# Two-layer graph message passing with edge coefficients, layer norm and gating

A Trainium2 kernel in raw Bass, and a series of changes to it. Each change is traced through the code, then its result is given.

Each layer walks blocks of 3200 edges with two buffers that alternate from block to block, over 128 partitions and 25 positions `g`. The Pool engine gathers most source rows into `xs` by indirect DMA; the remaining positions in `PICKED` are fetched by the tensor engine, whose `pick_rows` multiplies one-hot tiles from the scalar engine with a split table into the ring `psN`, and `select` on the vector engine reduces them. `outer` multiplies `xs` by the coefficients `coef` into `z`, and `sum_block` multiplies `z` with a one-hot of relative destinations into `psM`. The scalar engine copies these sums, the tensor engine transposes them into `psT` and forms `psR`, and `add_run` adds `psR` into `nodeT`, with further windows handled in `window`. Counting semaphores such as `picked`, `cand`, `z`, `mm`, `acc` and `free` order the engines.

## The inputs

The reference program's inputs, by name, type and shape:

~~~text
x: float32 [12500, 16]
src: int32 [400000]
dst: int32 [400000]
edge_attr_16: float32 [400000, 16]
edge_type_8: int32 [400000]
L0_gnn_W_e: float32 [16, 256]
L0_gnn_b_e: float32 [256]
L0_gnn_bias: float32 [16]
L1_gnn_edge_emb: float32 [8, 256]
L1_gnn_w_ih: float32 [48, 16]
L1_gnn_w_hh: float32 [48, 16]
L1_gnn_b_ih: float32 [48]
L1_gnn_b_hh: float32 [48]
~~~

## The kernel

This version passes the check below. Parts that the changes do not touch are left out, as marked.

~~~python
import concourse.bass as bass
from concourse import mybir
P = 128
F = 16
K2 = F * F
ALU = mybir.AluOpType
ACT = mybir.ActivationFunctionType
AX = mybir.AxisListType
F32 = mybir.dt.float32
F32R = mybir.dt.float32r
I32 = mybir.dt.int32
U16 = mybir.dt.uint16
BF16 = mybir.dt.bfloat16
G = 25
START = [0, 8, 15, G]
NS = len(START) - 1
LN_AT = (0, 12, 34, 56, 78, 98)
N_LN = len(LN_AT) - 1
PICKED = [4, 5, 6, 7, 13, 14, 21, 22, 23, 24, 20]
H = ((10, 10), (11, 10))
HM = max(max(h) for h in H)
SCUT = [[[sum(p < START[j] for p in PICKED[:h]) for j in range(NS + 1)] for h in hs] for hs in H]
HCUT = [[(0, 5, h) for h in hs] for hs in H]
NH = 2
TURN = (10, 12)
RING = 4
FILL = (8, 8)
WARM = 10
FIRST_S = (8, 8)
S_AT, T_AT, R_AT = (4, 1), (5, 3), (6, 5)
GATHERED = [[[[g for g in range(START[j], START[j + 1]) if g not in PICKED[:h]] for j in range(NS)] for h in hs] for hs in H]
assert all(2 * n % RING == 0 and n >= max(hs) for n, hs in zip(TURN, H))
HALF_1 = 5
MADE_0 = (H[0][0], HALF_1)
FIRST_GATHERED = [[[g for g in range(START[j], START[j + 1]) if g not in PICKED[m:h[0]]] for j in range(NS)] for m, h in zip(MADE_0, H)]
FIRST_PAIRS = [(5, 6), (6, 8), (8, 10)] + ([(10, 11)] if H[1][0] == 11 else [])
assert all(c[1] == HALF_1 for c in HCUT[1])
SUMMED = [(0, 4), (4, 6), (6, 10), (10, 11)]
assert all(PICKED[t] == PICKED[a] + t - a for a, b in SUMMED for t in range(a, b))
PAIRS = [[[(t, min(t + 2, h)) for t in range(0, h, 2)] for h in hs] for hs in H]
AFTER_OWN = ([{3: 0, 5: 1, 6: 2, 7: 3, 8: 4, 12: 5, 13: 6}] * 2, [{5: 0, 6: 1, 9: 2, 10: 3, 11: 4, 12: 5}] * 2)
AFTER_SUMS = (10, 7)
AFTER_LAST = ([{1: 8, 2: 9}] * 2, [{1: 6, 2: 7, 3: 8, 4: 9}, {1: 7, 2: 8, 3: 9, 4: 10}])
SUB = 4
GPAD = -(-G // SUB) * SUB
WN = 32
TC, NG = 5, 20
CHUNKS = (0, 1, 4, 2, 3)
PER_ROW = 98
ROW_MUL, ROW_SHIFT = 2675, 17
NG_MUL, NG_SHIFT = 205, 12
NG_LAST = PER_ROW - (TC - 1) * NG
assert 0 < NG_LAST <= NG and NG_LAST % 2 == 0 and CHUNKS[0] != TC - 1 != CHUNKS[-1] and all(n * NG_MUL >> NG_SHIFT == n // NG for n in range(PER_ROW))
BLK = P * G
LOG_WN = 5
ROW = 8
N_WIN = SUB
SUB_OF = [g % SUB for g in range(G)]
SUB_COLS = [SUB_OF.count(s) for s in range(SUB)]
COLUMN = [sum(SUB_COLS[:SUB_OF[g]]) + SUB_OF[:g].count(SUB_OF[g]) for g in range(G)]
FIRST_POS = [min(g for g in range(G) if SUB_OF[g] == s) for s in range(SUB)]
LAST_POS = [max(g for g in range(G) if SUB_OF[g] == s) for s in range(SUB)]
def build(nc, x, src, src_pick, dst, dst_rows_in, ea, etype, W_e, b_e, bias, A_t, w_ihT, w_hhT, b_ih, b_hh, out):
    N, NB = x.shape[0], src.shape[0]
    T = A_t.shape[0] // F
    assert NB % 2 == 1 and NB <= P and T * F == P
    R = P
    C = PER_ROW
    assert C == LN_AT[-1] and C * R >= N
    assert all((b - a - 1) * (F + 1) + P <= 512 for a, b in zip(LN_AT, LN_AT[1:]))
    ZW = K2 + 1 + F
    ZS = ZW + 1
    NPAD = N + P
    assert NPAD >= C * R
    N_MAX = (N - 1) // WN + 1
    AGG1 = 32
    ROWS1 = AGG1 + F
    FULL, LEFT = divmod(N, PER_ROW)
    assert FULL == P - 1 and 0 < LEFT < PER_ROW and (N // 2) * ROW_MUL < 2 ** 24
    assert all((n // 2) * ROW_MUL >> ROW_SHIFT == n // PER_ROW for n in range(N))
    GB = 7
    GC, GW = 4 * F, P
    n_gate = C // (2 * GB)
    N_HT = -(-C // 4)
    HT_OF = [int(g % 5 in (1, 3)) for g in range(N_HT)]
    OUT = ((0, 3), (3, 5), (5, 7))
    EARLY = OUT[1][1]
    assert OUT[-1][1] == n_gate
    assert (GB - 1) * GC + GW <= 512 and n_gate * 2 * GB == C
    PB = 512
    ROW_SHARE = (0, 5, 10, 2 * GB)
    ROWS_AHEAD = 3
    assert ROWS_AHEAD * 2 * GB * P <= G * ZS and 2 * GB * P <= BLK and R == P
    h_dram = nc.dram_tensor("h_rows", [C * R, F], F32, kind="Internal").ap()
    span_dram = nc.dram_tensor("block_span", [NB, ROW], I32, kind="Internal").ap()
    mod_dram = nc.dram_tensor("src_mod_rows", [NB, HM * P], U16, kind="Internal").ap()
    grp_dram = nc.dram_tensor("src_grp", [NB, P * HM], I32, kind="Internal").ap()
    from contextlib import ExitStack
    with ExitStack() as ctx:
        def sb(name, shape, dt=F32):
            return ctx.enter_context(nc.sbuf_tensor(name, shape, dt))[tuple(slice(None) for _ in shape)]
        def ps(name, shape):
            return ctx.enter_context(nc.psum_tensor(name, shape, F32))[tuple(slice(None) for _ in shape)]
        def sem(name):
            return ctx.enter_context(nc.semaphore(name))
# ... lines 106 to 110 left out
        HALF = [max(c[j + 1] - c[j] for cs in HCUT for c in cs) for j in range(NH)]
# ... lines 112 to 115 left out
        table_p = [sb(f"table_{n}", [P, PER_ROW * F], F32R) for n in ("hi", "lo")]
        neg_node = sb("neg_node", [P, TC])
        one = sb("one", [P, 1])
        zero = sb("zero", [P, 1])
        grp = [sb(f"grp{b}", [P, HM], I32) for b in range(2)]
        grp_hot = sb("grp_hot", [P, HM, NG])
        cand = sb("cand", [P, RING, F, NG])
        xs = [z[0][b][:, :, K2 + 1:ZW] for b in range(2)], [
            m[:, G * ZS - 2 - G * F:G * ZS - 2].rearrange("p (g f) -> p g f", f=F) for m in z_mem]
        idx = [sb(f"idx{b}", [P, G], I32) for b in range(2)]
        dstb = [sb(f"dstb{b}", [P, GPAD], I32) for b in range(2)]
        eab = [sb(f"eab{b}", [P, G, F]) for b in range(2)]
        typ = [sb(f"typ{b}", [P, G], I32) for b in range(2)]
# ... lines 129 to 150 left out
        ya, yb = (z_mem[1][0:R, k * C * F:(k + 1) * C * F].rearrange("r (c f) -> r c f", f=F) for k in range(2))
        rz = z_mem[1][0:R, 2 * C * F:4 * C * F].rearrange("r (c f) -> r c f", f=2 * F)
        h_pad = z_mem[1][0:R, 2 * C * F:4 * C * F].rearrange("r (c f) -> r c f", f=2 * F)
        st = [sb(f"st{k}", [R, C]) for k in range(4)]
        eps = sb("eps", [R, 1])
        w_sum = sb("w_sum", [P, 3])
        psM = ps("psM", [P, PB])
        psTR = ps("psTR", [P, PB])
        psT, psR = psTR[:, 0:3 * P], psTR[:, 3 * P:4 * P]
        psN = ps("psN", [P, RING, PB])
        psD = [ps(f"psD{b}", [P, PB]) for b in range(2)]
        coef = [[m[:, 0:G * F].rearrange("p (g n) -> p g n", n=F) for m in psD],
                [psD[0][:, b * G * T:(b + 1) * G * T].rearrange("p (g n) -> p g n", n=T) for b in range(2)]]
        rel = [psD[1 - b][:, PB - GPAD:PB] for b in range(2)]
        assert G * F <= PB - GPAD
        s_w = sem("s_w")
        s_zero = sem("s_zero")
        s_nz = sem("s_nz")
        s_n = sem("s_n")
        s_w0z = sem("s_w0z")
        s_const = sem("s_const")
# ... lines 172 to 208 left out
        s_tab = sem("s_tab")
        s_split = sem("s_split")
        s_first = sem("s_first")
        s_hi = sem("s_hi")
        s_loads = sem("s_loads")
        s_row = [sem(f"s_row_{e}") for e in ("dve", "act", "pool")]
        s_turn = sem("s_turn")
        s_done = sem("s_done")
        L = []
        for k in range(2):
            L.append(dict(
                idx=[sem(f"l{k}_idx{b}") for b in range(2)],
                inp=[sem(f"l{k}_in{b}") for b in range(2)],
                src=[[sem(f"l{k}_src{b}_{j}") for j in range(NH)] for b in range(2)],
                grp=[sem(f"l{k}_grp{b}") for b in range(2)],
                got=[[sem(f"l{k}_got{b}_{u}") for u in range(NS)] for b in range(2)],
                picked=sem(f"l{k}_picked"), pick_act=sem(f"l{k}_pick_act"),
                dist=sem(f"l{k}_dist"),
                cand=sem(f"l{k}_cand"),
# ... lines 228 to 234 left out
        def gates(g):
            j = g % 2 * 2
            return psN[0:R, j:j + 2, 0:GB * GC].rearrange("r j (c k) -> r j c k", k=GC)
        def ln_cols(g):
            return slice(LN_AT[g], LN_AT[g + 1])
        gate_rows = [z_mem[0][:, n * 2 * GB * P:(n + 1) * 2 * GB * P] for n in range(ROWS_AHEAD)] + [dst_mem[:, 0:2 * GB * P]]
        def rows_of_gate(g, n):
            c0, c1 = ROW_SHARE[n], ROW_SHARE[n + 1]
            to = gate_rows[g % len(gate_rows)][:, c0 * P:c1 * P].rearrange("p (c r) -> p c r", r=P)
            return to, nodeT[:, 0:C * P].rearrange("p (r c) -> p c r", c=C)[:, g * 2 * GB + c0:g * 2 * GB + c1, :]
        def gate_cols(g0, g1):
            return slice(g0 * 2 * GB, g1 * 2 * GB)
        def cols(t, c):
            return t[:, c:c + C * (R - 1) + 1:C]
        def rows_at(t, c0, c1):
            return t[0:2 * F, 0:C * R].rearrange("p (r c) -> p c r", c=C)[:, c0:c1, :]
        def chunk(t, c):
            g = NG if c < TC - 1 else NG_LAST
            return t[:, c * NG * F:(c * NG + g) * F].rearrange("p (f g) -> p f g", g=g)
        def table_parts(t, order):
            whole = (TC - 1) * NG * F
            return (t[:, 0:whole].rearrange(f"p (c {order}) -> p c f g", c=TC - 1, f=F),
                    t[:, whole:PER_ROW * F].rearrange(f"p ({order}) -> p f g", f=F))
# ... lines 258 to 264 left out
        def got_of(k, buf, j, r):
            return 16 * (len(GATHERED[k][buf][j]) * (r + 1) + (len(FIRST_GATHERED[k][j]) - len(GATHERED[k][0][j]) if buf == 0 else 0))
        def ahead(k, buf, r):
            return sum(H[k]) * r + buf * H[k][0]
        def picked_of(k, buf, r, n):
            return ahead(k, buf, r) + H[k][1] + n
        def cand_of(k, buf, r, n):
            return ahead(k, buf, r) + RING + n
# ... lines 273 to 281 left out
        def windows_of(eng, b):
            _, (n_win,) = nc.values_load_multi_w_load_instructions(
                span_row[0:1, bass.ds(b, 1), N_WIN:N_WIN + 1].rearrange("p a b -> p (a b)"), [eng.engine], min_val=0,
                max_val=N_MAX, skip_runtime_bounds_check_because="a count, worked out from the destinations")
            return n_win
        def counter(eng, name):
            at = eng.alloc_register(name)
            eng.reg_mov(at, 0)
            return at
        def for_each_window(eng, n_win, extra, body):
            with eng.Fori(1, n_win) as q:
                x = eng.snap(extra, min_val=0, max_val=NB * N_MAX)
                body(x, q)
                eng.reg_mov(extra, x + 1)
        block = ctx.enter_context(nc.Block())
        @block.sync
        def _(sp):
# ... lines 299 to 306 left out
            def load_idx(k, b, buf):
                sp.dma_start(idx[buf][:], src[bass.ds(b, 1), :].rearrange("a (p g) -> (a p) g", p=P)).then_inc(L[k]["idx"][buf], 16)
# ... lines 309 to 316 left out
            def load_half(k, b, buf, j):
                at = slice(HCUT[k][buf][j] * P, HCUT[k][buf][j + 1] * P)
                sp.dma_start(src_mod[buf][:, at], mod_dram[bass.ds(b, 1), at].rearrange("a n -> (a n)")
                             .partition_broadcast(P)).then_inc(L[k]["src"][buf][j], 16)
            def load_grp(k, b, buf):
                sp.dma_start(grp[buf][:], grp_dram[bass.ds(b, 1), :]
                             .rearrange("a (p t) -> (a p) t", p=P)).then_inc(L[k]["grp"][buf], 16)
# ... lines 324 to 327 left out
            def load_src(k, b, buf):
                for j in range(NH):
                    load_half(k, b, buf, j)
                load_grp(k, b, buf)
            def edge_loads(k):
                l = L[k]
                def more(b, buf, r):
# ... lines 335 to 342 left out
                    sp.wait_ge(l["rel"], b + 1)
                    sp.wait_ge(l["coef"], b + 1)
                    sp.sem_inc(s_loads)
                    load(k, b + 2, buf)
# ... lines 347 to 407 left out
            for n, qs in enumerate(OUT):
                sp.wait_ge(s_out, n + 1)
                store_nodes(out, yb, gate_cols(*qs), s_done)
            sp.wait_ge(s_done, 16 * (2 * len(OUT) + sum(gate_cols(*qs).start < LEFT for qs in OUT)))
        N_TAB = 48
        N_W = 11 * 16
        @block.gpsimd
        def _(pool):
            def gathers(k, table):
                l = L[k]
                def body(b, buf, r, first=False):
                    pool.wait_ge(l["idx"][buf], 16 * (r + 1))
                    pool.wait_ge(l["free"], b + 1)
                    pool.sem_inc(s_turn)
                    n = 0
                    for j in range(NS):
                        for g in (FIRST_GATHERED[k] if first else GATHERED[k][buf])[j]:
                            if not first:
                                if n in AFTER_OWN[k][buf]:
                                    pool.wait_ge(l["picked"], picked_of(k, buf, r, AFTER_OWN[k][buf][n] + 1))
                                    pool.sem_inc(s_turn)
                                if n in AFTER_LAST[k][buf]:
                                    pool.wait_ge(l["picked"], picked_of(k, 1 - buf, r - 1 + buf, AFTER_LAST[k][buf][n] + 1))
                                    pool.sem_inc(s_turn)
                                if n == AFTER_SUMS[k]:
                                    pool.wait_ge(l["mm"], b)
                                    pool.sem_inc(s_turn)
                            n += 1
                            pool.indirect_dma_start(
                                xs[k][buf][:, g, :], None, table,
                                bass.IndirectOffsetOnAxis(ap=idx[buf][:, g:g + 1], axis=0),
                            ).then_inc(l["got"][buf][j], 16)
                body(0, 0, 0, first=True)
                with pool.Fori(0, (NB - 1) // 2) as i:
                    body(2 * i + 1, 1, i)
                    body(2 * i + 2, 0, i + 1)
            pool.iota(col_i[:], [[1, P]], base=0, channel_multiplier=0).then_inc(s_const, 1)
            pool.memset(ident[:], 0.0).then_inc(s_const, 1)
            pool.wait_ge(s_const, 2)
            pool.affine_select(out=ident[:], in_=ident[:], compare_op=ALU.not_equal, fill=1.0, base=0,
                               pattern=[[-1, P]], channel_multiplier=1).then_inc(s_const, 1)
            pool.iota(chunk_node_i[:], [[P, TC]], base=0, channel_multiplier=1).then_inc(s_const, 1)
            gathers(0, x)
            for g in range(N_LN - 1):
                cs = ln_cols(g)
                pool.wait_ge(s_nm, g + 1)
                pool.tensor_tensor(yb[:, cs, :], ya[:, cs, :], h[:, cs, :], ALU.add).then_inc(s_nh, 1)
            for g in range(N_LN):
                cs = ln_cols(g)
# ... lines 457 to 461 left out
            def copy_rows(g):
                if g >= len(gate_rows):
                    pool.wait_ge(s_g, g - len(gate_rows) + 1)
                pool.tensor_copy(*rows_of_gate(g, 2)).then_inc(s_row[2], 1)
            pool.wait_ge(s_agg[1], 1)
# ... lines 467 to 477 left out
        def _(act):
            def evacuate(k):
                l = L[k]
                extra = counter(act, f"act_extra{k}")
                def sums_to_rows(tp, tS, w):
                    act.wait_ge(tp, w + 1)
                    if k == 0:
                        act.copy(sumT[:].rearrange("p a b -> p (a b)"), psT).then_inc(tS, 1)
                    else:
                        act.copy(sumT[:, 0, :], psT[:, 0:P]).then_inc(tS, 1)
                def pick_half(b, buf, r, j):
                    n, lo, hi = TC * (NH * b + j), HCUT[k][buf][j] * P, HCUT[k][buf][j + 1] * P
                    def distances(*turns):
                        for i in turns:
                            if i == 0 and isinstance(b, int) and b == 0:
                                act.wait_ge(s_first, 32)
                            elif i == 0:
                                act.wait_ge(l["src"][buf][j], 16 * (r + buf))
                            c = CHUNKS[i]
                            act.wait_ge(l["pick_act"], n + i)
                            act.activation(dist[(TC * j + i) % 2][:, 0:hi - lo], src_mod[buf][:, lo:hi],
                                           ACT.Abs, bias=neg_node[:, c:c + 1]).then_inc(l["dist"], 1)
                    def picks(*turns):
                        for i in turns:
                            if i == 0:
                                act.wait_ge(l["picked"], picked_of(k, 1 - buf, r - 1 + buf, HCUT[k][1 - buf][j + 1]))
                            act.wait_ge(l["dist"], n + i + 1)
                            act.activation(pick[j][:, CHUNKS[i], 0:hi - lo], dist[(TC * j + i) % 2][:, 0:hi - lo], ACT.Relu,
                                           bias=one[:, 0:1], scale=-1.0).then_inc(l["pick_act"], 1)
                    return distances, picks
                def whole_half(b, buf, r, j):
                    distances, picks = pick_half(b, buf, r, j)
                    for turns in ((0, 1), (2, 3), (4,)):
                        distances(*turns)
                        picks(*turns)
                def copy_coef(b, buf, r):
                    act.wait_ge(l["inp"][buf], 32 * (r + 1))
                    act.wait_ge(l["z"], NS * b)
                    act.wait_ge(l["match"], b)
                    act.copy(coef[0][buf], eab[buf][:]).then_inc(l["coef"], 1)
                def sums_to_sbuf(mS):
                    W = ZW if k == 0 else P
                    act.copy(sumS[:, 0:W], psM[:, 0:W]).then_inc(mS, 1)
                def first_sums(b):
                    act.wait_ge(l["mm"], b + 1)
                    sums_to_sbuf(l["mS"])
                def first_rows(b):
                    sums_to_rows(l["tp"], l["tS"], b)
                def sums_of_windows(n_win):
                    def window(x, q):
                        act.wait_ge(l["mm_x"], x + 2)
                        sums_to_sbuf(l["mS_x"])
                        sums_to_rows(l["tp_x"], l["tS_x"], x)
                    with act.If(n_win > 1):
                        for_each_window(act, n_win, extra, window)
                def begin():
                    if k == 0:
                        copy_coef(0, 0, 0)
                        whole_half(1, 1, 0, 0)
                    else:
                        whole_half(0, 0, 0, 1)
                def first_body():
                    if k == 1:
                        whole_half(1, 1, 0, 0)
                    whole_half(1, 1, 0, 1)
                    if k == 0:
                        copy_coef(1, 1, 0)
                        act.wait_ge(s_meta, 1)
                    whole_half(2, 0, 1, 0)
                    n_win = windows_of(act, 0)
                    first_sums(0)
                    first_rows(0)
                    if k == 0:
                        copy_coef(2, 0, 1)
                    sums_of_windows(n_win)
                def body(b, buf, r):
                    more1 = not (isinstance(b, int) and b + 1 >= NB)
                    more2 = not (isinstance(b, int) and b + 2 >= NB)
                    n_win = windows_of(act, b)
                    if k == 0:
                        if more1:
                            whole_half(b + 1, 1 - buf, r + buf, 1)
                        if more2:
                            distances, picks = pick_half(b + 2, buf, r + 1, 0)
                            distances(0, 1)
                        first_sums(b)
                        if more2:
                            picks(0, 1)
                        first_rows(b)
                        if more2:
                            copy_coef(b + 2, buf, r + 1)
                    else:
                        if more1:
                            distances, picks = pick_half(b + 1, 1 - buf, r + buf, 1)
                            distances(0, 1)
                            picks(0, 1)
                        first_sums(b)
                        if more1:
                            distances(2, 3)
                            picks(2, 3)
                        first_rows(b)
                        if more1:
                            distances(4)
                            picks(4)
                        if more2:
                            distances, picks = pick_half(b + 2, buf, r + 1, 0)
                            distances(0, 1)
                            picks(0, 1)
                    if more2:
                        distances(2, 3)
                        picks(2, 3)
                        distances(4)
                        picks(4)
                    sums_of_windows(n_win)
                return begin, lambda: for_each_block(act, first_body, body)
            def h_to_rows():
                for g in range(N_HT):
                    if HT_OF[g] == 0:
                        c0, c1 = 4 * g, min(4 * g + 4, C)
                        act.wait_ge(s_ht, g + 1)
                        act.copy(rows_at(nodeT, c0, c1), psN[0:2 * F, (g + 1) % 4, 0:(c1 - c0) * R].rearrange("p (c r) -> p c r", r=R)).then_inc(s_hc[0], 1)
            act.wait_ge(s_init, 1)
            load_table(act, x)
            act.wait_ge(s_zero, 1)
            act.copy(nodeT[:], zero[:, 0:1].to_broadcast([P, NPAD])).then_inc(s_nz, 1)
            act.wait_ge(s_tab, N_TAB)
            for rows, hi in zip(table_parts(table, "g f"), table_parts(table_p[0], "f g")):
                ins = act.copy(hi, rows)
            ins.then_inc(s_hi, 1)
            act.wait_ge(s_node, 1)
            begin, blocks_of = evacuate(0)
# ... lines 609 to 612 left out
            def roots(summed, n, cs, done):
                act.wait_ge(summed, n)
                act.activation(st[2][:, cs], st[1][:, cs], ACT.Sqrt, bias=eps[:, 0:1], scale=1.0 / F).then_inc(done, 1)
# ... lines 616 to 626 left out
            def squares(g):
                act.wait_ge(s_var1, g + 1)
                act.activation(ya[:, gate_cols(g, g + 1), :], yb[:, gate_cols(g, g + 1), :], ACT.Square).then_inc(s_sq1, 1)
# ... lines 630 to 634 left out
            def copy_rows(g):
                if g >= len(gate_rows):
                    act.wait_ge(s_g, g - len(gate_rows) + 1)
                act.copy(*rows_of_gate(g, 1)).then_inc(s_row[1], 1)
            act.wait_ge(s_agg[1], 1)
            for g in range(ROWS_AHEAD):
# ... lines 641 to 656 left out
        def _(pe):
            def sums(k):
                l = L[k]
                extra = counter(pe, f"pe_extra{k}")
                W = ZW if k == 0 else P
                def bank(buf, t):
                    return (TURN[k] * buf + t) % RING
                def pick_rows(b, buf, r, t):
                    j = max(j for j in range(NH) if HCUT[k][buf][j] <= t)
                    at = (t - HCUT[k][buf][j]) * P
                    if t >= RING:
                        pe.wait_ge(l["cand"], cand_of(k, buf, r, t - RING + 1))
                    else:
                        last = max(u for u in range(H[k][1 - buf]) if (u - t - TURN[k]) % RING == 0)
                        pe.wait_ge(l["cand"], cand_of(k, 1 - buf, r - 1 + buf, last + 1))
                    for i, c in enumerate(CHUNKS):
                        if at == 0:
                            pe.wait_ge(l["pick_act"], TC * (NH * b + j) + i + 2)
                        rows = psN[:, bank(buf, t), 0:NG * F].rearrange("p (f g) -> p f g", g=NG)
                        for part in range(2):
                            cells = chunk(table_p[part], c)
                            mm = pe.matmul(rows[:, :, 0:cells.shape[2]], pick[j][:, c, at:at + P], cells,
                                           start=(i == 0 and part == 0), stop=(i == TC - 1 and part == 1))
                    mm.then_inc(l["picked"], 1)
                def flush_transposes(tp):
                    if k == 0:
                        for c in range(2):
                            pe.transpose(psT[:, c * P:c * P + P], sumS[:, c * P:c * P + P], ident[:])
                        pe.transpose(psT[:, 2 * P:3 * P], sumS[:, 2 * P:3 * P], ident[:]).then_inc(tp, 1)
                    else:
                        pe.transpose(psT[:, 0:P], sumS[:, 0:P], ident[:]).then_inc(tp, 1)
                def flush_result(res):
                    if k == 0:
                        for c in range(2):
                            pe.matmul(psR[:, 0:P], W0[:, c, :], sumT[:, c, :], start=(c == 0), stop=False)
                        pe.matmul(psR[:, 0:P], W0[:, 2, :], sumT[:, 2, :], start=False, stop=True).then_inc(res, 1)
                    else:
                        pe.matmul(psR[:, 0:P], A1[:], sumT[:, 0, :], start=True, stop=True).then_inc(res, 1)
                def first_transposes(b):
                    pe.wait_ge(l["mS"], b + 1)
                    pe.wait_ge(l["acc"], SUB * b + 1)
                    flush_transposes(l["tp"])
                def first_result(b):
                    pe.wait_ge(l["tS"], b + 1)
                    flush_result(l["res"])
                def sum_block(buf, mm_done, steps_of=None):
                    for g in range(G):
                        s = SUB_OF[g]
                        if steps_of is not None and g in START:
                            pe.wait_ge(l["z"], NS * (steps_of + 1) + START.index(g) + 1)
                        mm = pe.matmul(psM[s * WN:(s + 1) * WN, 0:W], onehot[buf][:, g, :], z[k][buf][:, g, 0:W],
                                       start=(g == FIRST_POS[s]), stop=(g == LAST_POS[s]))
                    mm.then_inc(mm_done, 1)
                def keep_busy():
                    pe.wait_ge(l["cand"], cand_of(k, 0, (NB - 1) // 2, H[k][0]))
                    fill(FILL[k])
                def fill(n):
                    for i in range(n):
                        pe.matmul(psN[:, 0, 0:NG * F], table_p[0][:, i * P:(i + 1) * P], table_p[0][:, 0:NG * F], start=True, stop=True)
                def sums_of_windows(b, buf, n_win):
                    def window(x, q):
                        pe.wait_ge(l["match_x"], x + 1)
                        sum_block(buf, l["mm_x"])
                        pe.wait_ge(l["mS_x"], x + 1)
                        pe.wait_ge(l["acc"], SUB * b + SUB + 1)
                        pe.wait_ge(l["acc_x"], SUB * x + 1)
                        flush_transposes(l["tp_x"])
                        pe.wait_ge(l["tS_x"], x + 1)
                        flush_result(l["res_x"])
                        pe.wait_ge(l["acc_x"], SUB * x + SUB + 1)
                    with pe.If(n_win > 1):
                        for_each_window(pe, n_win, extra, window)
                    pe.sem_inc(l["free"], 1)
                def first_body():
# ... lines 731 to 737 left out
                    n_win = windows_of(pe, 0)
                    pe.wait_ge(l["match"], 1)
                    pe.wait_ge(l["z"], 2 * NS)
                    sum_block(0, l["mm"])
                    for t in range(FIRST_S[k], H[k][1]):
# ... lines 743 to 746 left out
                def body(b, buf, r):
                    more1 = not (isinstance(b, int) and b + 1 >= NB)
                    n_win = windows_of(pe, b)
                    if not more1:
                        keep_busy()
                    for t in range(H[k][1 - buf]):
                        if more1:
                            pick_rows(b + 1, 1 - buf, r + buf, t)
                        if t == S_AT[k]:
                            pe.wait_ge(l["match"], b + 1)
                            if more1:
                                pe.wait_ge(l["z"], NS * (b + 1) + NS)
                                sum_block(buf, l["mm"])
                            else:
                                sum_block(buf, l["mm"], b)
                        if t == T_AT[k]:
                            first_transposes(b)
                        if t == R_AT[k]:
                            first_result(b)
                            sums_of_windows(b, buf, n_win)
# ... lines 767 to 778 left out
            for g in range(N_HT):
                pe.wait_ge(s_hs, 1 + max(n for n in range(N_LN) if LN_AT[n] <= min(4 * g + 4, C) - 1))
                if g >= 4:
                    pe.wait_ge(s_hc[HT_OF[g - 4]], HT_OF[:g - 3].count(HT_OF[g - 4]))
                else:
                    pe.wait_ge(s_nm, (N_LN if g == 3 else g + 2))
                for c in range(4 * g, min(4 * g + 4, C)):
                    t = pe.transpose(psN[0:2 * F, (g + 1) % 4, (c - 4 * g) * R:(c - 4 * g + 1) * R],
                                     h_pad[:, c, :], ident[0:R, 0:R])
                t.then_inc(s_ht, 1)
            for n in range(2):
                pe.wait_ge(s_hc[n], HT_OF.count(n))
            sums(1)
            pe.wait_ge(s_agg[1], 1)
# ... lines 793 to 804 left out
        def _(dve):
            steps = [0]
            def step(ins):
                steps[0] += 1
                ins.then_inc(s_v, 1)
                dve.wait_ge(s_v, steps[0])
            def bc(t, n):
                return t.unsqueeze(2).to_broadcast([t.shape[0], t.shape[1], n])
# ... lines 813 to 822 left out
            def aggregate(k):
# ... lines 824 to 827 left out
                extra = counter(dve, f"dve_extra{k}")
                def add_run(res, acc, w, s):
                    if s == 0:
                        dve.wait_ge(res, w + 1)
                    dve.wait_ge(acc, SUB * w + s + 1)
                    v = nodeT[p0:p1, bass.ds(dve.snap(at[s], min_val=0, max_val=N - 1), WN)]
                    return dve.tensor_tensor(v, v, psR[p0:p1, s * WN:(s + 1) * WN], ALU.add).then_inc(acc, 1)
                def group_hot(b, buf, r):
                    if isinstance(b, int) and b == 0:
                        dve.wait_ge(s_first, 32)
                    else:
                        dve.wait_ge(l["grp"][buf], 16 * (r + buf))
                    dve.tensor_tensor(grp_hot[:, 0:H[k][buf], :], col_f[:, 0:NG].unsqueeze(1).to_broadcast([P, H[k][buf], NG]),
                                      bc(grp[buf][:, 0:H[k][buf]], NG), ALU.is_equal).then_inc(l["hot_g"], 1)
                def select(b, buf, r, t0, t1):
                    m, a = t1 - t0, (TURN[k] * buf + t0) % RING
                    g0, g1 = next(g for g in SUMMED if g[0] <= t0 < g[1])
                    dve.wait_ge(l["sel"], ahead(k, buf, r) + g0)
                    dve.wait_ge(l["hot_g"], b + 1)
                    dve.wait_ge(l["picked"], picked_of(k, buf, r, t1))
                    dve.tensor_tensor(
                        cand[:, t0 - g0:t1 - g0], psN[:, a:a + m, 0:NG * F].rearrange("p m (f g) -> p m f g", g=NG),
                        grp_hot[:, t0:t1, :].unsqueeze(2).to_broadcast([P, m, F, NG]), ALU.mult).then_inc(l["cand"], m)
                    if t1 == g1:
                        t0 = max(g0, MADE_0[k]) if isinstance(b, int) and b == 0 else g0
                        dve.wait_ge(l["cand"], cand_of(k, buf, r, t1))
                        dve.tensor_reduce(xs[k][buf][:, PICKED[t0]:PICKED[t1 - 1] + 1, :], cand[:, t0 - g0:t1 - g0],
                                          AX.X, ALU.add).then_inc(l["sel"], t1 - t0)
                def relative(b, buf, r):
                    dve.wait_ge(l["inp"][buf], 32 * (r + 1))
                    dve.tensor_tensor(rel[buf].rearrange("p (m s) -> p m s", s=SUB), dstb[buf][:].rearrange("p (m s) -> p m s", s=SUB),
                                      lo_f[:, bass.ds(b, 1), :].to_broadcast([P, GPAD // SUB, SUB]), ALU.subtract).then_inc(l["rel"], 1)
                def match(buf):
                    return dve.tensor_tensor(onehot[buf][:], col_f[:, 0:WN].unsqueeze(1).to_broadcast([P, G, WN]),
                                             bc(rel[buf][:, 0:G], WN), ALU.is_equal)
                def match_block(b, buf, r):
                    relative(b, buf, r)
                    if k == 1:
                        dve.tensor_tensor(coef[1][buf], col_f[:, 0:T].unsqueeze(1).to_broadcast([P, G, T]),
                                          bc(typ[buf], T), ALU.is_equal).then_inc(l["coef"], 1)
                    dve.wait_ge(l["rel"], b + 1)
                    match(buf).then_inc(l["match"], 1)
                def outer(b, buf, r, j):
                    cs, m = slice(START[j], START[j + 1]), START[j + 1] - START[j]
                    dve.wait_ge(l["got"][buf][j], got_of(k, buf, j, r))
                    dve.wait_ge(l["sel"], ahead(k, buf, r) + SCUT[k][buf][j + 1])
                    dve.wait_ge(l["coef"], b + 1)
                    dve.tensor_tensor(
                        z[k][buf][:, cs, 0:n * F].rearrange("p g (k i) -> p g k i", i=F),
                        coef[k][buf][:, cs, :].unsqueeze(3).to_broadcast([P, m, n, F]),
                        xs[k][buf][:, cs, :].unsqueeze(2).to_broadcast([P, m, n, F]), ALU.mult).then_inc(l["z"], 1)
                def load_windows(b):
                    _, vals = nc.values_load_multi_w_load_instructions(
                        span_row[0:1, bass.ds(b, 1), 0:N_WIN + 1].rearrange("p a b -> p (a b)"), [dve.engine], min_val=0,
                        max_val=N, skip_runtime_bounds_check_because="nodes and a count, all worked out from the destinations")
                    return vals[0:SUB], vals[N_WIN]
                def rows_of_windows(b, buf, lo, n_win):
                    def window(x, q):
                        dve.tensor_scalar(rel[buf], rel[buf], float(WN), None, ALU.subtract).then_inc(l["rel_x"], 1)
                        dve.wait_ge(l["mm"], b + 1)
                        dve.wait_ge(l["mm_x"], x + 1)
                        dve.wait_ge(l["rel_x"], x + 1)
                        match(buf).then_inc(l["match_x"], 1)
                        dve.wait_ge(l["acc"], SUB * b + SUB + 1)
                        for s in range(SUB):
                            dve.reg_mov(at[s], lo[s] + q * WN)
                            add_run(l["res_x"], l["acc_x"], x, s)
                        dve.wait_ge(l["acc_x"], SUB * x + SUB + 1)
                    for s in range(SUB):
                        dve.reg_mov(at[s], lo[s])
# ... lines 898 to 900 left out
                def first_body():
                    def selects(*pairs):
                        for n in pairs:
                            select(1, 1, 0, *PAIRS[k][1][n])
                    if k == 0:
                        group_hot(1, 1, 0)
                        outer(0, 0, 0, 0)
                        before_blocks()
                        selects(0)
                        match_block(0, 0, 0)
                        outer(0, 0, 0, 1)
                        selects(1)
                    else:
# ... lines 914 to 940 left out
                def body(b, buf, r):
                    more1 = not (isinstance(b, int) and b + 1 >= NB)
                    more2 = not (isinstance(b, int) and b + 2 >= NB)
                    nxt = (b + 1, 1 - buf, r + buf)
                    def selects(*pairs):
                        if more1:
                            for n in pairs:
                                select(*nxt, *PAIRS[k][1 - buf][n])
                    outer(b, buf, r, 2)
                    if not more1:
                        vals = load_windows(b)
                        if k == 0:
                            before_change()
                    if not (k == 0 and isinstance(b, int) and b == 1):
                        selects(0)
                    if more1:
                        match_block(*nxt)
                    selects(1)
                    if more1:
                        outer(*nxt, 0)
                    selects(2)
                    if k == 0 and more1:
                        outer(*nxt, 1)
                    rows_of_windows(b, buf, *(load_windows(b) if more1 else vals))
                    if not more1:
                        dve.wait_ge(l["acc"], SUB * NB + 1)
                        dve.sem_inc(s_agg[k], 1)
                        if k == 0:
                            centre_x()
                    if k == 1 and more1:
                        outer(*nxt, 1)
                    selects(*range(3, len(PAIRS[k][1 - buf])))
                    if more2:
                        group_hot(b + 2, buf, r + 1)
                for_each_block(dve, first_body, body)
            def centre(cs):
                step(dve.tensor_reduce(st[0][:, cs], ya[:, cs, :], AX.X, ALU.add))
                step(dve.scalar_tensor_tensor(yb[:, cs, :], bc(st[0][:, cs], F), -1.0 / F, ya[:, cs, :], ALU.mult, ALU.add))
            def sum_squares(cs):
                step(dve.tensor_reduce(st[1][:, cs], ya[:, cs, :], AX.X, ALU.add))
            def scale(cs):
                step(dve.tensor_tensor(yb[:, cs, :], yb[:, cs, :], bc(st[3][:, cs], F), ALU.mult))
            for k, l in enumerate(L):
                dve.sem_inc(l["z"], NS)
                dve.sem_inc(l["free"], 1)
                halves = NH if k == 0 else 1
                dve.sem_inc(l["picked"], picked_of(k, 0, 0, MADE_0[k]))
                dve.sem_inc(l["pick_act"], TC * halves + 1)
                dve.sem_inc(l["cand"], cand_of(k, 0, 0, MADE_0[k]))
                dve.sem_inc(l["sel"], ahead(k, 0, 0) + MADE_0[k])
                if k == 0:
                    dve.sem_inc(l["hot_g"], 1)
# ... lines 993 to 1042 left out
            def before_blocks():
                dve.wait_ge(s_spr, 32)
                dve.wait_ge(s_w, N_W)
                step(dve.tensor_reduce(w_sum[:], W0[:, :, 0:F], AX.X, ALU.add))
                step(dve.scalar_tensor_tensor(W0[:, :, 0:F], bc(w_sum[:], F), -1.0 / F, W0[:, :, 0:F], ALU.mult, ALU.add))
                step(dve.tensor_copy(lo_f[:], lo_i[:, :, 0:SUB]))
                dve.sem_inc(s_meta, 1)
                dve.wait_ge(s_nz, 1)
# ... lines 1051 to 1055 left out
            def centre_x():
                step(dve.tensor_reduce(st[0][:], h[:], AX.X, ALU.add))
                step(dve.scalar_tensor_tensor(h[:], bc(st[0][:], F), -1.0 / F, h[:], ALU.mult, ALU.add))
# ... lines 1059 to 1108 left out
            def rows_out(n):
                scale(gate_cols(*OUT[n]))
                dve.sem_inc(s_out, 1)
            def inverse(n, cs):
                dve.wait_ge(s_a1, n)
                step(dve.reciprocal(st[3][:, cs], st[2][:, cs]))
# ... lines 1115 to 1142 left out
_INS = ["x", "src", "src_pick", "dst", "dst_rows", "edge_attr_16", "edge_type_8", "W_e", "b_e", "bias", "A_t", "w_ihT", "w_hhT", "b_ih", "b_hh"]
def kernel(x, src, dst, edge_attr_16, edge_type_8, L0_gnn_W_e, L0_gnn_b_e, L0_gnn_bias, L1_gnn_edge_emb,
# ... lines 1145 to 1149 left out
    def blocks(a, columns):
        a = np.asarray(a)
        a = a.reshape(-1, G, P, *a.shape[1:])[:, columns].swapaxes(1, 2)
        return a.reshape(len(a), -1)
# ... lines 1154 to 1165 left out
    for name in _INS:
        a = np.ascontiguousarray(given[name])
        arrays[f"in_{name}"] = a
        args.append(nc.dram_tensor(f"in_{name}", a.shape, mybir.dt.from_np(a.dtype), kind="ExternalInput").ap())
    args.append(nc.dram_tensor("out_0", x.shape, F32, kind="ExternalOutput").ap())
# ... lines 1171 to 1174 left out
~~~

## The check

Each version is built for the chip and then run in the instruction-level simulator with its race detector on. The run must end, and the outputs must be finite and agree with the reference within bounds. A version can fail by a data race (a PSUM bank conflict among them), a semaphore race, a deadlock, NaN or inf, wrong values, a read of memory that it has not written, or a refusal by the build. The simulator fills memory that was never written with NaN and refuses most reads of bytes that still belong to an earlier tile.

## Change 1, to the kernel above

~~~diff
--- before.py
+++ after.py
@@ -22,8 +22,9 @@
 SCUT = [[[sum(p < START[j] for p in PICKED[:h]) for j in range(NS + 1)] for h in hs] for hs in H]
 HCUT = [[(0, 5, h) for h in hs] for hs in H]
 NH = 2
-TURN = (10, 12)
-RING = 4
+RING = 6
+TURN = (12, 12)
+N_CAND = 4
 FILL = (8, 8)
 WARM = 10
 FIRST_S = (8, 8)
@@ -119,7 +120,7 @@
         zero = sb("zero", [P, 1])
         grp = [sb(f"grp{b}", [P, HM], I32) for b in range(2)]
         grp_hot = sb("grp_hot", [P, HM, NG])
-        cand = sb("cand", [P, RING, F, NG])
+        cand = sb("cand", [P, N_CAND, F, NG])
         xs = [z[0][b][:, :, K2 + 1:ZW] for b in range(2)], [
             m[:, G * ZS - 2 - G * F:G * ZS - 2].rearrange("p (g f) -> p g f", f=F) for m in z_mem]
         idx = [sb(f"idx{b}", [P, G], I32) for b in range(2)]
@@ -155,14 +156,13 @@
         eps = sb("eps", [R, 1])
         w_sum = sb("w_sum", [P, 3])
         psM = ps("psM", [P, PB])
-        psTR = ps("psTR", [P, PB])
-        psT, psR = psTR[:, 0:3 * P], psTR[:, 3 * P:4 * P]
+        psT, psR = psM[:, 0:3 * P], psM[:, 3 * P:4 * P]
         psN = ps("psN", [P, RING, PB])
-        psD = [ps(f"psD{b}", [P, PB]) for b in range(2)]
-        coef = [[m[:, 0:G * F].rearrange("p (g n) -> p g n", n=F) for m in psD],
-                [psD[0][:, b * G * T:(b + 1) * G * T].rearrange("p (g n) -> p g n", n=T) for b in range(2)]]
-        rel = [psD[1 - b][:, PB - GPAD:PB] for b in range(2)]
-        assert G * F <= PB - GPAD
+        psD = ps("psD", [P, PB])
+        coef = [[psD[:, 0:G * F].rearrange("p (g n) -> p g n", n=F)] * 2,
+                [psD[:, b * G * T:(b + 1) * G * T].rearrange("p (g n) -> p g n", n=T) for b in range(2)]]
+        rel = [psD[:, PB - (b + 1) * GPAD:PB - b * GPAD] for b in range(2)]
+        assert ZW <= 3 * P and max(G * F, 2 * G * T) <= PB - 2 * GPAD
         s_w = sem("s_w")
         s_zero = sem("s_zero")
         s_nz = sem("s_nz")
@@ -510,11 +510,6 @@
                     for turns in ((0, 1), (2, 3), (4,)):
                         distances(*turns)
                         picks(*turns)
-                def copy_coef(b, buf, r):
-                    act.wait_ge(l["inp"][buf], 32 * (r + 1))
-                    act.wait_ge(l["z"], NS * b)
-                    act.wait_ge(l["match"], b)
-                    act.copy(coef[0][buf], eab[buf][:]).then_inc(l["coef"], 1)
                 def sums_to_sbuf(mS):
                     W = ZW if k == 0 else P
                     act.copy(sumS[:, 0:W], psM[:, 0:W]).then_inc(mS, 1)
@@ -532,7 +527,6 @@
                         for_each_window(act, n_win, extra, window)
                 def begin():
                     if k == 0:
-                        copy_coef(0, 0, 0)
                         whole_half(1, 1, 0, 0)
                     else:
                         whole_half(0, 0, 0, 1)
@@ -541,14 +535,11 @@
                         whole_half(1, 1, 0, 0)
                     whole_half(1, 1, 0, 1)
                     if k == 0:
-                        copy_coef(1, 1, 0)
                         act.wait_ge(s_meta, 1)
                     whole_half(2, 0, 1, 0)
                     n_win = windows_of(act, 0)
                     first_sums(0)
                     first_rows(0)
-                    if k == 0:
-                        copy_coef(2, 0, 1)
                     sums_of_windows(n_win)
                 def body(b, buf, r):
                     more1 = not (isinstance(b, int) and b + 1 >= NB)
@@ -564,8 +555,6 @@
                         if more2:
                             picks(0, 1)
                         first_rows(b)
-                        if more2:
-                            copy_coef(b + 2, buf, r + 1)
                     else:
                         if more1:
                             distances, picks = pick_half(b + 1, 1 - buf, r + buf, 1)
@@ -753,6 +742,7 @@
                         if more1:
                             pick_rows(b + 1, 1 - buf, r + buf, t)
                         if t == S_AT[k]:
+                            pe.wait_ge(l["acc"], SUB * b + 1)
                             pe.wait_ge(l["match"], b + 1)
                             if more1:
                                 pe.wait_ge(l["z"], NS * (b + 1) + NS)
@@ -860,9 +850,15 @@
                 def match(buf):
                     return dve.tensor_tensor(onehot[buf][:], col_f[:, 0:WN].unsqueeze(1).to_broadcast([P, G, WN]),
                                              bc(rel[buf][:, 0:G], WN), ALU.is_equal)
+                def coefficients(b, buf):
+                    dve.wait_ge(l["z"], NS * (b + 1))
+                    dve.tensor_copy(coef[0][buf], eab[buf][:]).then_inc(l["coef"], 1)
                 def match_block(b, buf, r):
                     relative(b, buf, r)
-                    if k == 1:
+                    if k == 0:
+                        if not (isinstance(b, int) and b == 0):
+                            coefficients(b, buf)
+                    else:
                         dve.tensor_tensor(coef[1][buf], col_f[:, 0:T].unsqueeze(1).to_broadcast([P, G, T]),
                                           bc(typ[buf], T), ALU.is_equal).then_inc(l["coef"], 1)
                     dve.wait_ge(l["rel"], b + 1)
@@ -904,6 +900,8 @@
                             select(1, 1, 0, *PAIRS[k][1][n])
                     if k == 0:
                         group_hot(1, 1, 0)
+                        dve.wait_ge(l["inp"][0], 32)
+                        coefficients(0, 0)
                         outer(0, 0, 0, 0)
                         before_blocks()
                         selects(0)
~~~

This change widens `psN` to six banks, moves `psT` and `psR` into the bank of `psM`, and keeps one layer-0 `coef` region in `psD`, filled on the vector engine. Two things are to be checked: whether every `sum_block`, the one in `window` included, writes `psM` only after `add_run` has read `psR`, and whether `coefficients` rewrites `coef` only after the previous block's `outer` calls, on a reachable `z` count.

`psT` is columns 0 to 383 and `psR` columns 384 to 511 of the bank that `sum_block` writes. The first `add_run` already waits for `acc` at 1, so the count starts there and is 4b + 1 after block b - 1's four adds; the new `pe.wait_ge(l["acc"], SUB * b + 1)` asks for exactly that. In `window`, `sum_block` waits for `match_x`. The vector `window` itself waits for `acc` at `SUB * b + SUB + 1`, which only vector adds raise, so block b's adds are queued ahead of its `match`. The Trainium skill's page "PSUM — Partial Sum Buffer" calls VectorE's queue strict FIFO. A later window follows the `acc_x` wait. `psR` is read before every write.

`z` starts at 3 and gains one per `outer`, so `NS * (b + 1)` means that all three calls of every block before b are complete. In `body`, `outer(b, buf, r, 2)` is issued ahead of `match_block(*nxt)`, which calls `coefficients` for b + 1; block 0 asks for the initial 3. The counts are reachable and `coef` is rewritten after its last reader.

Verdict: it passes the check.

Result: the version passed the check.

## Change 2, to the kernel above

~~~diff
--- before.py
+++ after.py
@@ -22,8 +22,9 @@
 SCUT = [[[sum(p < START[j] for p in PICKED[:h]) for j in range(NS + 1)] for h in hs] for hs in H]
 HCUT = [[(0, 5, h) for h in hs] for hs in H]
 NH = 2
-TURN = (10, 12)
-RING = 4
+RING = 6
+TURN = (12, 12)
+N_CAND = 4
 FILL = (8, 8)
 WARM = 10
 FIRST_S = (8, 8)
@@ -119,7 +120,7 @@
         zero = sb("zero", [P, 1])
         grp = [sb(f"grp{b}", [P, HM], I32) for b in range(2)]
         grp_hot = sb("grp_hot", [P, HM, NG])
-        cand = sb("cand", [P, RING, F, NG])
+        cand = sb("cand", [P, N_CAND, F, NG])
         xs = [z[0][b][:, :, K2 + 1:ZW] for b in range(2)], [
             m[:, G * ZS - 2 - G * F:G * ZS - 2].rearrange("p (g f) -> p g f", f=F) for m in z_mem]
         idx = [sb(f"idx{b}", [P, G], I32) for b in range(2)]
@@ -155,14 +156,22 @@
         eps = sb("eps", [R, 1])
         w_sum = sb("w_sum", [P, 3])
         psM = ps("psM", [P, PB])
-        psTR = ps("psTR", [P, PB])
-        psT, psR = psTR[:, 0:3 * P], psTR[:, 3 * P:4 * P]
+        psT, psR = psM[:, 0:3 * P], psM[:, 3 * P:4 * P]
         psN = ps("psN", [P, RING, PB])
-        psD = [ps(f"psD{b}", [P, PB]) for b in range(2)]
-        coef = [[m[:, 0:G * F].rearrange("p (g n) -> p g n", n=F) for m in psD],
-                [psD[0][:, b * G * T:(b + 1) * G * T].rearrange("p (g n) -> p g n", n=T) for b in range(2)]]
-        rel = [psD[1 - b][:, PB - GPAD:PB] for b in range(2)]
-        assert G * F <= PB - GPAD
+        psD = ps("psD", [P, PB])
+        RUN = NG * F
+        assert ZW <= 3 * P and all((START[j + 1] - START[j]) * F <= PB - RUN for j in range(NS))
+        def coef_of(k, buf, j):
+            n = F if k == 0 else T
+            if k == 0 and buf == 1:
+                m = psN[:, j, RUN:RUN + (START[j + 1] - START[j]) * n]
+            else:
+                at = buf * G * n if k == 1 else 0
+                m = psD[:, at + START[j] * n:at + START[j + 1] * n]
+            return m.rearrange("p (g n) -> p g n", n=n)
+        types = [psD[:, b * G * T:(b + 1) * G * T].rearrange("p (g n) -> p g n", n=T) for b in range(2)]
+        rel = [psD[:, PB - (b + 1) * GPAD:PB - b * GPAD] for b in range(2)]
+        assert max(G * F, 2 * G * T) <= PB - 2 * GPAD
         s_w = sem("s_w")
         s_zero = sem("s_zero")
         s_nz = sem("s_nz")
@@ -514,7 +523,12 @@
                     act.wait_ge(l["inp"][buf], 32 * (r + 1))
                     act.wait_ge(l["z"], NS * b)
                     act.wait_ge(l["match"], b)
-                    act.copy(coef[0][buf], eab[buf][:]).then_inc(l["coef"], 1)
+                    if buf == 0:
+                        act.copy(psD[:, 0:G * F].rearrange("p (g n) -> p g n", n=F), eab[buf][:]).then_inc(l["coef"], 1)
+                    else:
+                        for j in range(NS):
+                            ins = act.copy(coef_of(k, buf, j), eab[buf][:, START[j]:START[j + 1], :])
+                        ins.then_inc(l["coef"], 1)
                 def sums_to_sbuf(mS):
                     W = ZW if k == 0 else P
                     act.copy(sumS[:, 0:W], psM[:, 0:W]).then_inc(mS, 1)
@@ -863,7 +877,7 @@
                 def match_block(b, buf, r):
                     relative(b, buf, r)
                     if k == 1:
-                        dve.tensor_tensor(coef[1][buf], col_f[:, 0:T].unsqueeze(1).to_broadcast([P, G, T]),
+                        dve.tensor_tensor(types[buf], col_f[:, 0:T].unsqueeze(1).to_broadcast([P, G, T]),
                                           bc(typ[buf], T), ALU.is_equal).then_inc(l["coef"], 1)
                     dve.wait_ge(l["rel"], b + 1)
                     match(buf).then_inc(l["match"], 1)
@@ -874,7 +888,7 @@
                     dve.wait_ge(l["coef"], b + 1)
                     dve.tensor_tensor(
                         z[k][buf][:, cs, 0:n * F].rearrange("p g (k i) -> p g k i", i=F),
-                        coef[k][buf][:, cs, :].unsqueeze(3).to_broadcast([P, m, n, F]),
+                        coef_of(k, buf, j).unsqueeze(3).to_broadcast([P, m, n, F]),
                         xs[k][buf][:, cs, :].unsqueeze(2).to_broadcast([P, m, n, F]), ALU.mult).then_inc(l["z"], 1)
                 def load_windows(b):
                     _, vals = nc.values_load_multi_w_load_instructions(
~~~

This change widens `psN` to six banks, puts `psT` and `psR` in the bank of `psM`, and places odd blocks' layer-0 coefficients in spare `psN` columns. Two things are to be checked: whether `sum_block` starts writing `psM` only after `add_run` has read the previous `psR`, and whether accesses to the coefficients in `psN` are kept apart from the matmuls of `pick_rows` in the same banks.

`psR` now lies in the bank of `psM`, and `body` gains no `acc` wait. From block 2 on, though, except in the last block, where `keep_busy` waits for all of that block's candidates, pick 0 of `pick_rows` runs before `sum_block` and waits for `cand` of block b's candidate 6. `selects(*range(3, len(PAIRS[k][1 - buf])))` supplies it behind `rows_of_windows` of block b - 1, so those adds come first.

For odd blocks `copy_coef` writes `psN` banks 0, 1 and 2. For block 1 it waits for `z` at 3, the starting value, and for `match` at 1. `match_block(0, 0, 0)` follows `selects(0)`, which waits for `picked` at 22, two above the initial 20: picks 0 and 1 only. Pick 2 goes to bank 2; its `cand` wait is 15, below the initial 16. Nothing orders its last matmul, in columns 0 to 319, against the scalar copy for j = 2, in columns 320 to 479. The Trainium skill's page "PSUM — Partial Sum Buffer" makes such a pair collide by bank and quadrant, whatever the columns: a data race.

`outer` reading bank 0 beside pick 6 is a second fault, met later because it waits for `coef`.

Verdict: it fails with a data race.

Result: the version failed with a data race.

~~~text
PsumBankConflict: PSUM bank conflict (core 0): Activation WRITE(psN) and the earlier PE WRITE(psN) both use PSUM bank 3, partitions 0-31, and nothing orders them: the earlier instruction is PE instruction #30 and engine Activation is only synchronized with PE instructions through #20. Two engines may not access one 2048-byte PSUM bank within the same 32-partition quadrant at the same time, reads included and whether or not their bytes overlap (here partitions 0-127 on PE and 0-127 on Activation): the bank is one single-ported RAM per partition and the hardware does not arbitrate. On trn2 the NEFF runs to completion and NRT reports TRAINIUM_NC_ERROR_TYPE_PSUM_COLLISION (NRT_EXEC_COMPLETED_WITH_ERR, code 1004), a colliding read can return corrupted data and a colliding Activation or DVE write is mostly dropped; measured for every pairing of a PE write, an Activation read or write and a DVE read or write in one block, clean across quadrants and across banks. Order the two with a semaphore wait, or put them on different banks. (neuron-cc's scheduler fences such pairs, in a pass concourse does not run; Tile serializes the accesses to each PSUM bank.)
[cut]
~~~

## Change 3, on top of change 1

~~~diff
--- before.py
+++ after.py
@@ -28,7 +28,7 @@
 FILL = (8, 8)
 WARM = 10
 FIRST_S = (8, 8)
-S_AT, T_AT, R_AT = (4, 1), (5, 3), (6, 5)
+S_AT, T_AT, R_AT = (4, 2), (5, 4), (6, 6)
 GATHERED = [[[[g for g in range(START[j], START[j + 1]) if g not in PICKED[:h]] for j in range(NS)] for h in hs] for hs in H]
 assert all(2 * n % RING == 0 and n >= max(hs) for n, hs in zip(TURN, H))
 HALF_1 = 5
@@ -704,10 +704,10 @@
                         pe.matmul(psN[:, 0, 0:NG * F], table_p[0][:, i * P:(i + 1) * P], table_p[0][:, 0:NG * F], start=True, stop=True)
                 def sums_of_windows(b, buf, n_win):
                     def window(x, q):
+                        pe.wait_ge(l["acc"], SUB * b + SUB + 1)
                         pe.wait_ge(l["match_x"], x + 1)
                         sum_block(buf, l["mm_x"])
                         pe.wait_ge(l["mS_x"], x + 1)
-                        pe.wait_ge(l["acc"], SUB * b + SUB + 1)
                         pe.wait_ge(l["acc_x"], SUB * x + 1)
                         flush_transposes(l["tp_x"])
                         pe.wait_ge(l["tS_x"], x + 1)
~~~

This change moves layer 1's sums, transposes and result one pick later each, and makes `window` wait on `acc` before its `sum_block`. Two things are to be checked: whether `pick_rows` up to the new `T_AT` and `R_AT` needs no `cand` or `pick_act` count that itself waits on `tp` or `res`, and whether `acc` reaches `SUB * b + SUB + 1` without needing that `sum_block`.

Layer 1 now runs `sum_block` after pick 2, the transposes after pick 4 and the result after pick 6. Picks 0 to 5 of block b + 1 wait for candidates of block b, which the vector engine makes in the body before. Pick 6 waits for candidate 0 of block b + 1, from `selects(0)`, ahead of `rows_of_windows`, whose `add_run` waits for `res`. `pick_act` is asked for only where `at == 0`, at picks 0 and 5. Half 0 was made in the scalar engine's previous body. Turn 4 of half 1 is issued behind `first_rows(b)`, which waits for `tp`; the transposes at 4 precede pick 5. No pick needs a `tp` or `res` still to come.

`acc` starts at 1, so `SUB * b + SUB + 1` is block b's four adds. They need `res` at b + 1, from `first_result(b)`, issued in the line before `sums_of_windows`. The vector `window` waits for the same count, which only vector adds raise, so they already stood ahead of `match_x`. The moved wait asks for nothing from `sum_block`.

Verdict: it passes the check.

Result: the version passed the check.

## Change 4, on top of change 1

~~~diff
--- before.py
+++ after.py
@@ -1,3 +1,4 @@
+import itertools
 import concourse.bass as bass
 from concourse import mybir
 P = 128
@@ -39,9 +40,9 @@
 SUMMED = [(0, 4), (4, 6), (6, 10), (10, 11)]
 assert all(PICKED[t] == PICKED[a] + t - a for a, b in SUMMED for t in range(a, b))
 PAIRS = [[[(t, min(t + 2, h)) for t in range(0, h, 2)] for h in hs] for hs in H]
-AFTER_OWN = ([{3: 0, 5: 1, 6: 2, 7: 3, 8: 4, 12: 5, 13: 6}] * 2, [{5: 0, 6: 1, 9: 2, 10: 3, 11: 4, 12: 5}] * 2)
-AFTER_SUMS = (10, 7)
-AFTER_LAST = ([{1: 8, 2: 9}] * 2, [{1: 6, 2: 7, 3: 8, 4: 9}, {1: 7, 2: 8, 3: 9, 4: 10}])
+AFTER_OWN = ([{7: 3}, {7: 3}], [{11: 4}, {11: 4}])
+AFTER_SUMS = (10, 8)
+AFTER_LAST = ([{2: 9}] * 2, [{4: 9}, {4: 10}])
 SUB = 4
 GPAD = -(-G // SUB) * SUB
 WN = 32
@@ -87,6 +88,8 @@
     OUT = ((0, 3), (3, 5), (5, 7))
     EARLY = OUT[1][1]
     assert OUT[-1][1] == n_gate
+    SPAN_AT = max(ROW * NB, 2 * GB * P)
+    assert SPAN_AT + ROW * NB <= BLK
     assert (GB - 1) * GC + GW <= 512 and n_gate * 2 * GB == C
     PB = 512
     ROW_SHARE = (0, 5, 10, 2 * GB)
@@ -155,6 +158,7 @@
         st = [sb(f"st{k}", [R, C]) for k in range(4)]
         eps = sb("eps", [R, 1])
         w_sum = sb("w_sum", [P, 3])
+        turn = sb("turn", [P, 2])
         psM = ps("psM", [P, PB])
         psT, psR = psM[:, 0:3 * P], psM[:, 3 * P:4 * P]
         psN = ps("psN", [P, RING, PB])
@@ -212,12 +216,13 @@
         s_hi = sem("s_hi")
         s_loads = sem("s_loads")
         s_row = [sem(f"s_row_{e}") for e in ("dve", "act", "pool")]
-        s_turn = sem("s_turn")
+        s_tick = sem("s_tick")
         s_done = sem("s_done")
         L = []
         for k in range(2):
             L.append(dict(
                 idx=[sem(f"l{k}_idx{b}") for b in range(2)],
+                turn=sem(f"l{k}_turn"),
                 inp=[sem(f"l{k}_in{b}") for b in range(2)],
                 src=[[sem(f"l{k}_src{b}_{j}") for j in range(NH)] for b in range(2)],
                 grp=[sem(f"l{k}_grp{b}") for b in range(2)],
@@ -415,23 +420,26 @@
         def _(pool):
             def gathers(k, table):
                 l = L[k]
+                turns = [1 + len(AFTER_OWN[k][u]) + len(AFTER_LAST[k][u]) + 1 for u in range(2)]
                 def body(b, buf, r, first=False):
+                    before = 1 if first else 2 + turns[1] * r + turns[0] * (r if buf == 1 else r - 1)
+                    made = itertools.count()
+                    def wait_in_turn(s, value):
+                        pool.wait_ge(l["turn"], before + next(made))
+                        pool.wait_ge(s, value)
+                        pool.tensor_tensor(turn[:, 1:2], turn[:, 0:1], turn[:, 0:1], ALU.add).then_inc(l["turn"], 1)
                     pool.wait_ge(l["idx"][buf], 16 * (r + 1))
-                    pool.wait_ge(l["free"], b + 1)
-                    pool.sem_inc(s_turn)
+                    wait_in_turn(l["free"], b + 1)
                     n = 0
                     for j in range(NS):
                         for g in (FIRST_GATHERED[k] if first else GATHERED[k][buf])[j]:
                             if not first:
                                 if n in AFTER_OWN[k][buf]:
-                                    pool.wait_ge(l["picked"], picked_of(k, buf, r, AFTER_OWN[k][buf][n] + 1))
-                                    pool.sem_inc(s_turn)
+                                    wait_in_turn(l["picked"], picked_of(k, buf, r, AFTER_OWN[k][buf][n] + 1))
                                 if n in AFTER_LAST[k][buf]:
-                                    pool.wait_ge(l["picked"], picked_of(k, 1 - buf, r - 1 + buf, AFTER_LAST[k][buf][n] + 1))
-                                    pool.sem_inc(s_turn)
+                                    wait_in_turn(l["picked"], picked_of(k, 1 - buf, r - 1 + buf, AFTER_LAST[k][buf][n] + 1))
                                 if n == AFTER_SUMS[k]:
-                                    pool.wait_ge(l["mm"], b)
-                                    pool.sem_inc(s_turn)
+                                    wait_in_turn(l["mm"], b)
                             n += 1
                             pool.indirect_dma_start(
                                 xs[k][buf][:, g, :], None, table,
@@ -447,6 +455,8 @@
             pool.affine_select(out=ident[:], in_=ident[:], compare_op=ALU.not_equal, fill=1.0, base=0,
                                pattern=[[-1, P]], channel_multiplier=1).then_inc(s_const, 1)
             pool.iota(chunk_node_i[:], [[P, TC]], base=0, channel_multiplier=1).then_inc(s_const, 1)
+            pool.memset(turn[:], 0.0).then_inc(s_tick, 1)
+            pool.wait_ge(s_tick, 1)
             gathers(0, x)
             for g in range(N_LN - 1):
                 cs = ln_cols(g)
@@ -704,10 +714,10 @@
                         pe.matmul(psN[:, 0, 0:NG * F], table_p[0][:, i * P:(i + 1) * P], table_p[0][:, 0:NG * F], start=True, stop=True)
                 def sums_of_windows(b, buf, n_win):
                     def window(x, q):
+                        pe.wait_ge(l["acc"], SUB * b + SUB + 1)
                         pe.wait_ge(l["match_x"], x + 1)
                         sum_block(buf, l["mm_x"])
                         pe.wait_ge(l["mS_x"], x + 1)
-                        pe.wait_ge(l["acc"], SUB * b + SUB + 1)
                         pe.wait_ge(l["acc_x"], SUB * x + 1)
                         flush_transposes(l["tp_x"])
                         pe.wait_ge(l["tS_x"], x + 1)
@@ -981,6 +991,7 @@
             for k, l in enumerate(L):
                 dve.sem_inc(l["z"], NS)
                 dve.sem_inc(l["free"], 1)
+                dve.sem_inc(l["turn"], 1)
                 halves = NH if k == 0 else 1
                 dve.sem_inc(l["picked"], picked_of(k, 0, 0, MADE_0[k]))
                 dve.sem_inc(l["pick_act"], TC * halves + 1)
~~~

This change thins the waits between gathers, chains those left through a small Pool add and a `turn` semaphore, and moves the `acc` wait in `window` ahead of `sum_block`. Two things are to be checked: whether `before` plus `made` equals the `turn` count at every `wait_in_turn` across the loop, and whether the remaining `free`, `picked` and `mm` waits keep gathers into `xs` safe and reachable.

`turn` starts at 1 through `dve.sem_inc(l["turn"], 1)`, and each `wait_in_turn` adds one. The first body makes one call, at 1. Every later body makes four: `free`, one entry of each list, and `mm`. The keys 7, 2 and 10, or 11, 4 and 8, all lie below the 15 or 14 gathers of such a body, so each is met once and `turns`, which is [4, 4], is right. Block 1 begins at 2, block 2 at 2 + 4 = 6, block 3 at 10, block 4 at 2 + 8 + 4 = 14. Each wait names the count that the previous add left.

After the first block, gathers write positions outside `PICKED[:h]`; the earlier users of that buffer are `outer` and `sum_block` of block b - 2. `free` starts with two increments and gains one after each block's `sums_of_windows`, so b + 1 lies past block b - 2. The remaining `picked` waits want block b - 1's last pick and at most five own picks, all of half 0, which use candidates of block b - 1. `mm` at b is `sum_block` of block b - 1. None needs a gather still to be issued.

Verdict: it passes the check.

Result: the version passed the check.

## Change 5, on top of change 4

~~~diff
--- before.py
+++ after.py
@@ -40,9 +40,9 @@
 SUMMED = [(0, 4), (4, 6), (6, 10), (10, 11)]
 assert all(PICKED[t] == PICKED[a] + t - a for a, b in SUMMED for t in range(a, b))
 PAIRS = [[[(t, min(t + 2, h)) for t in range(0, h, 2)] for h in hs] for hs in H]
-AFTER_OWN = ([{7: 3}, {7: 3}], [{11: 4}, {11: 4}])
-AFTER_SUMS = (10, 8)
-AFTER_LAST = ([{2: 9}] * 2, [{4: 9}, {4: 10}])
+AFTER_OWN = ([{3: 0, 5: 1, 6: 2, 7: 3, 8: 4, 12: 5, 13: 6}] * 2, [{5: 0, 6: 1, 9: 2, 10: 3, 11: 4, 12: 5}] * 2)
+AFTER_SUMS = (10, 7)
+AFTER_LAST = ([{1: 8, 2: 9}] * 2, [{1: 6, 2: 7, 3: 8, 4: 9}, {1: 7, 2: 8, 3: 9, 4: 10}])
 SUB = 4
 GPAD = -(-G // SUB) * SUB
 WN = 32
@@ -88,8 +88,6 @@
     OUT = ((0, 3), (3, 5), (5, 7))
     EARLY = OUT[1][1]
     assert OUT[-1][1] == n_gate
-    SPAN_AT = max(ROW * NB, 2 * GB * P)
-    assert SPAN_AT + ROW * NB <= BLK
     assert (GB - 1) * GC + GW <= 512 and n_gate * 2 * GB == C
     PB = 512
     ROW_SHARE = (0, 5, 10, 2 * GB)
@@ -216,6 +214,7 @@
         s_hi = sem("s_hi")
         s_loads = sem("s_loads")
         s_row = [sem(f"s_row_{e}") for e in ("dve", "act", "pool")]
+        s_turn = sem("s_turn")
         s_tick = sem("s_tick")
         s_done = sem("s_done")
         L = []
~~~

This change restores the longer `AFTER_OWN` and `AFTER_LAST` lists and the old `AFTER_SUMS`, drops `SPAN_AT`, and declares `s_turn` again, keeping `wait_in_turn`. Two things are to be checked: whether each `body` makes exactly `turns[buf]` calls of `wait_in_turn`, so that `before` matches `turn`, and whether every restored `picked` and `mm` wait is met without the gathers that follow it.

`turns` is computed from the lists: 1 + 7 + 2 + 1 = 11 in layer 0 and 1 + 6 + 4 + 1 = 12 in layer 1. The largest keys are 13 and 12; a body after the first issues 15 gathers in layer 0 and 14 or 15 in layer 1, so every key and `AFTER_SUMS` is met once. `turn` starts at 1 and the first body adds one. Layer 0 blocks begin at 2, 13 and 24, layer 1 blocks at 2, 14 and 26, which is what `before` gives.

The furthest own wait in layer 0 is pick 6, before gather 13. It needs candidate 0 of its own block, from `selects(0)`, which stands ahead of `outer(*nxt, 0)`, the first line to wait for that block's `got`. In layer 1 it is pick 5, before gather 12, which needs candidate 5 of the previous block and pick tiles behind that block's `tp`, sent at `T_AT` 3. `AFTER_LAST` ends at the previous block's 10 or 11 picks. `mm` at b needs no gather after the previous block's. Each wait is met by work that asks for no later gather; no printed line uses `s_turn`.

Verdict: it passes the check.

Result: the version passed the check.
